# A change to a kernel

A Trainium2 kernel in raw Bass. Each change is traced through the code before it is run; then its result is given, and at the end why.

## The inputs

From the reference program:

~~~python
kernel_name = 'mk_gnn_preln_d1_gnn_r32_bc9a25'
~~~

The reference program's inputs, by name, type and shape:

~~~text
x: float32 [3125, 64]
src: int32 [53125]
dst: int32 [53125]
edge_attr_64: float32 [53125, 64]
L0_gnn_u: float32 [1, 16]
L0_gnn_W1a: float32 [128, 128]
L0_gnn_b1a: float32 [128]
L0_gnn_W1b: float32 [64, 128]
L0_gnn_b1b: float32 [64]
L0_gnn_W2a: float32 [128, 128]
L0_gnn_b2a: float32 [128]
L0_gnn_W2b: float32 [64, 128]
L0_gnn_b2b: float32 [64]
L0_gnn_Wr: float32 [64, 128]
L0_gnn_br: float32 [64]
~~~

## The kernel

This version passes the check below. Parts that the changes do not touch are left out, as marked.

~~~python
import math
from contextlib import ExitStack
import concourse.bass as bass
from concourse import mybir
ORDER = "OOOO" + "CO" * 8 + "O" * 7
TILE_A, TILE_B = 116, 115
def lane_edges(E):
    lanes, e = [], 0
    for kind in ORDER:
        for fill in (128,) * 16 if kind == "O" else (TILE_A, TILE_B) * 8:
            lanes += [e + p if p < fill and e + p < E else -1 for p in range(128)]
            e += fill
    assert e >= E
    return lanes
def gnn_layer(nc, x_chunks, x, src_cols, dst, dst_blocks, dst_cols, edges_T, w_early, w_late, out):
    f32, i32, bf16 = mybir.dt.float32, mybir.dt.int32, mybir.dt.bfloat16
    ALU, ACT, AX = mybir.AluOpType, mybir.ActivationFunctionType, mybir.AxisListType
    N, D = x.shape
    HID = 128
    EP = edges_T.shape[1]
    GE, BE, K = 1024, 512, 8
    NG, NBK, NP = EP // GE, EP // BE, EP // GE // 2
    E_REAL = 53125
    NB, BN = 25, 125
    NQ, PK = NB + 1, 2 * K
    WS, HB = 64, 256
# ... lines 27 to 29 left out
    UNIT, UNITS = TILE_A + TILE_B, K // 2
# ... lines 31 to 39 left out
    KT = [K] * NG
# ... lines 41 to 58 left out
    C = [math.ceil((expected(ph) + 4 * math.sqrt(expected(ph))) / 128) for ph in range(NPH)]
# ... lines 60 to 62 left out
    BEGIN = [sum(C[:ph]) * NB * 128 for ph in range(NPH)]
    SLOTS = sum(C) * NB * 128
    SPILL = 2 * GE * max(PAIRS)
    RW, SW = HID + 16, HID + 2
    MARK, ONE, DEST = HID, HID + 1, HID + 2
    HW = DEST + 1
# ... lines 69 to 72 left out
    C_CAP, C_BEGIN = CT * 128, CR * UNITS * 128
# ... lines 74 to 77 left out
    HR, PR = 2, 4
# ... lines 79 to 87 left out
    EB, DB, WB, PB = 3, 4, 2, 4
    TPR = 12
    BUSY = 20
    RR = 4
# ... lines 92 to 96 left out
        for b0 in range(0, NB, m):
# ... lines 98 to 103 left out
        kind, ph, b0, m = v
# ... lines 105 to 108 left out
    after = [[] for _ in range(NG)]
# ... lines 110 to 137 left out
    sum_no = {r: n for n, r in enumerate(r for r, v in enumerate(rounds) if v[0] == "sum")}
# ... lines 139 to 145 left out
        kind, ph, b0, m = rounds[r]
        return max([q for q in range(r) if rounds[q][0] == "sum" and rounds[q][2] < b0 + m and b0 < rounds[q][2] + rounds[q][3]],
                   default=None)
    with ExitStack() as ctx:
# ... lines 150 to 162 left out
        marks = sb("marks", [128, BN])
        bucket_row = sb("bucket_row", [128, NQ])
# ... lines 165 to 170 left out
        wc = sb("wc", [HID, HID])
# ... lines 172 to 186 left out
        zh = sb("zh", [HID, NB * BN])
# ... lines 188 to 201 left out
        eq_all = sb("eq", [128, 2, PK, NQ], bf16)
# ... lines 203 to 209 left out
        eo = sb("eo", [128, EB, GE])
        pw = sb("pw", [128, WB, KW, HID])
        pay = sb("pay", [128, PB, K, RW])
        rows = sb("rows", [128, RR, TPR, RW])
        oh2 = sb("oh2", [128, 2, TPR, BN])
# ... lines 215 to 227 left out
        unit_row = sb("unit_row", [128, K + 1, 2])
        unit_p = sb("unit_p", [128, 2])
        bucket_p = sb("bucket_p", [128, 1])
        steps = sb("steps", [UNITS * NB, 2, NB, PK + 1], bf16)
# ... lines 232 to 237 left out
        sbar = sb("sbar", [BN, 2, 3, HID])
        flat_pay2 = pay2[:].rearrange("p r u w -> p (r u w)")
        sbarT, zt, z1T = (flat_pay2[:, k * 6 * BN:(k + 1) * 6 * BN].rearrange("p (q n) -> p q n", q=2) for k in range(3))
# ... lines 241 to 243 left out
        proj_dram = nc.dram_tensor("proj_dram", (N, HID), f32, kind="Internal").ap()
        flat_rows = rows[:].rearrange("p r t w -> p (r t w)")
        NS = NB * (PK + 1)
# ... lines 247 to 249 left out
        pg = flat_rows[:, 3400:3400 + HID]
        s_ea = flat_rows[:, 3600:3600 + HID]
        s_miss = flat_rows[0:1, 3800:3800 + 3 * BN]
        s_onehot = pay[:].rearrange("p u k w -> p (u k w)")[:, 0:NB * BN].rearrange("p (b i) -> p b i", b=NB)
        dst_at = sb("dst_at", [128, 1], i32)
        dst_all = sb("dst_all", [128, NG * K], i32)
# ... lines 256 to 261 stand in the diff
            hTt="h_transposed", hTe="hT_evacuated",
            lane="lanes_made", ones="ones_row_set", pw="window_projected", pc="window_copied",
            wm="weights_combined", we="combined_evacuated",
            oh="onehot_made", H="hidden_made", rl="hidden_relu", H_half="first_half_hidden_made", rl_half="first_half_hidden_relu", pos="slots_ready",
            rc="row_counts", rk="ranks_made", rkd="ranks_moved_on", rkf="ranks_checked",
            bc="windows_checked", bt="check_transposed", ct="counts_transposed", bd="least_count",
            oh2="sum_onehot_made", ag="round_summed", tk="round_taken",
            xh="h_part_made", xhe="h_part_added", zh="z_h_made", zhe="z_h_evacuated",
            rec="reciprocal_counts", sb="mean_made", sT="mean_transposed", sTe="mean_T_evacuated", z="z_made", za="z_added", zr="z_relu",
            o="out_made", oe="out_added", out="out_stored", flag="flag_set")
        names.update(oha="onehot_made_by_scalar", ml="lanes_negated", sqo="distances_squared")
        S = {k: sem(v) for k, v in names.items()}
# ... lines 274 to 284 left out
        s_rows = [sem(f"regions_loaded_{u}") for u in range(RR)]
        L = {k: sem("slow_" + k) for k in ("dst", "ea", "pg", "H", "r", "hot", "use", "acc", "sums", "stage", "iota", "gate", "p", "pe", "pj",
                                           "mean", "meanT", "meanTe", "z", "za", "zr", "o", "oe", "step", "out")}
        def slow_acc(b):
            return bank[0:BN, 4 + b // 7, (b % 7) * 65:(b % 7) * 65 + 65]
        def region(ph, b, m):
            if ph == CH:
                first = C_BEGIN + b * C_CAP
                return pairs_dram[first:first + m * C_CAP, :].rearrange("(v p t) w -> p v (t w)", p=128, t=CT)
            first = BEGIN[ph] + b * C[ph] * 128
# ... lines 295 to 324 left out
        def _(sp):
# ... lines 326 to 332 left out
            def load_edges(g):
                if g >= EB:
                    sp.wait_ge(S["H"], g - EB + 1)
                sp.dma_start(eo[rest_half(g), g % EB, :], edges_T[:, g * GE:(g + 1) * GE]).then_inc(s_ea_in[g % EB], 16)
# ... lines 337 to 343 left out
            def load_edge_weights(u):
                sp.dma_start(pw[rest_half(u), u, :, :], w_early[WS + 1:WS + 1 + D, :].unsqueeze(1).to_broadcast((D, KW, HID))).then_inc(s_we[u], 16)
            def clear(ph, piece):
# ... lines 347 to 349 left out
                sp.dma_start(per[b0:b1, LEAST[ph]:, :].rearrange("b (p t) w -> p b (t w)", t=2),
                             zeros[0:n, 0:2 * RW].unsqueeze(1).to_broadcast((n, b1 - b0, 2 * RW))).then_inc(s_fill[ph], 16)
            def clear_chunks(piece):
                b0, b1 = CLEAR_PIECES[piece]
                per = pairs_dram[C_BEGIN:C_BEGIN + NB * C_CAP, :].rearrange("(b s) w -> b s w", b=NB)
                sp.dma_start(per[b0:b1, C_LEAST:, :].rearrange("b (p t) w -> p b (t w)", t=2),
                             zeros[0:C_ROOM // 2, :].unsqueeze(1).to_broadcast((C_ROOM // 2, b1 - b0, 4 * RW))).then_inc(s_cfill, 16)
# ... lines 357 to 364 left out
            sp.dma_start(hT[D:D + 1, ONES_EARLY:N].rearrange("o (a p) -> o a p", p=BN),
                         ones_row[:, 0:BN].unsqueeze(1).to_broadcast((1, (N - ONES_EARLY) // BN, BN))).then_inc(s_ones, 16)
# ... lines 367 to 382 left out
            def load_round(r):
# ... lines 384 to 392 left out
                if sum_no[r] >= RR:
                    sp.wait_ge(S["ag"], round_of[sum_no[r] - RR] + 1)
                sp.dma_start(round_tiles(r), region(ph, b0, m)).then_inc(s_rows[sum_no[r] % RR], 16)
# ... lines 396 to 427 left out
            with sp.If(is_bad > 0):
                for half in range(2):
                    with sp.Fori(0, NG * K) as t:
                        sp.wait_ge(L["use"], t + (half * NG * K + 1))
# ... lines 432 to 436 left out
        def _(pool):
# ... lines 438 to 453 left out
            count(bucket_row[:], [[1, NQ]], 0, 0).then_inc(S["const"], 1)
            G.memset(all_rows[:], 1.0).then_inc(S["const"], 1)
# ... lines 456 to 458 left out
            G.memset(base[:, :, NB:NQ], float(SLOTS + SPILL)).then_inc(S["id"], 1)
            pool.wait_ge(S["id"], 3)
            G.affine_select(out=below[:], in_=below[:], compare_op=ALU.is_gt, fill=0.0, base=0,
                            pattern=[[1, 128]], channel_multiplier=-1).then_inc(S["const"], 1)
            for n in range(1, len(RUNS) - 1):
                last = lanes_from(n)
            last.then_inc(S["lane"], 1)
            count(marks[:], [[1, BN]], 1, 0).then_inc(S["const"], 1)
# ... lines 467 to 471 left out
            for g in range(NG):
# ... lines 473 to 489 left out
                if g == 0:
                    pool.wait_ge(S["rl_half"], 1)
                else:
                    pool.wait_ge(S["rl"], g + 1)
                for k in range(KT[g]):
                    if g == 0 and k == K // 2:
                        pool.wait_ge(S["rl"], 1)
                    pool.indirect_dma_start(out=slots_dram[:, :], out_offset=bass.IndirectOffsetOnAxis(ap=pos_i[:, u, k:k + 1], axis=0),
                                            in_=pay[:, u, k, :], in_offset=None, bounds_check=None).then_inc(s_sc[u], 16)
            pool.wait_ge(S["flag"], 1)
            is_bad = pool.value_load(flag[0:1, 0:1], min_val=0, max_val=1)
            with pool.If(is_bad > 0):
# ... lines 502 to 504 left out
                for half in range(2):
                    with pool.Fori(0, NG * K) as t:
                        pool.wait_ge(L["stage"], t + (half * NG * K + 1))
# ... lines 508 to 511 left out
        def _(dve):
            V = nc.vector
            done = [0]
            def link(ins):
                done[0] += 1
                ins.then_inc(S["v"], 1)
                dve.wait_ge(S["v"], done[0])
# ... lines 519 to 525 left out
            def variance(part):
                b0, b1 = X_PARTS[part]
                dve.wait_ge(S["sq"], part + 1)
                link(V.tensor_reduce(stat[:, 1, b0:b1], ot[:, b0:b1, :], axis=AX.X, op=ALU.add))
                V.tensor_scalar(stat[:, 1, b0:b1], stat[:, 1, b0:b1], 1.0 / D, EPS, ALU.mult, ALU.add).then_inc(S["var"], 1)
            def make_h(part):
# ... lines 532 to 535 left out
                V.tensor_tensor(h[:, b0:b1, :], xc[:, b0:b1, :], stat[:, 3, b0:b1].unsqueeze(2).to_broadcast((BN, b1 - b0, D)),
# ... lines 537 to 540 left out
            V.memset(pay[:].rearrange("p u k w -> p (u k) w")[:, :, SW:RW], 0.0)
            V.memset(pay[:].rearrange("p u k w -> p (u k) w")[:, :, ONE:SW], 1.0).then_inc(S["pad"], 1)
# ... lines 543 to 546 left out
            link(V.tensor_scalar(lane[:, 0:RUNS[1], :], lane[:, 0:RUNS[1], :], 1.0 / PER_NODE, MAGIC, ALU.mult, ALU.add))
            link(V.tensor_scalar(lane[:, 0:RUNS[1], :], lane[:, 0:RUNS[1], :], -MAGIC, place[:], ALU.add, ALU.add))
            dve.wait_ge(s_src, 16)
            link(V.tensor_scalar(srci[:], src_in[:], 1.0 / NB, 0.5 / NB - 0.5, ALU.mult, ALU.add))
            make_h(0)
            link(V.tensor_scalar(srci[:], srci[:], MAGIC, -MAGIC, ALU.add, ALU.add))
            link(V.tensor_scalar(srci[:], srci[:], float(BN - 1), None, ALU.min))
            link(V.scalar_tensor_tensor(srcq[:], srci[:], -float(NB), src_in[:], ALU.mult, ALU.add))
            def ranks_a(j):
                i = O_PAIRS[j]
                q = srcq[:, 2 * i:2 * i + 2, :].rearrange("p g k -> p (g k)")
# ... lines 558 to 564 stand in the diff
                V.tensor_tensor(fours, twos_two[:, :, 0, :], twos_two[:, :, 1, :], ALU.add).then_inc(S["rc"], 1)
            def ranks_b(j):
                i = O_PAIRS[j]
                dve.wait_ge(S["rk"], j + 1)
                link(V.tensor_tensor(slot_t[:], RANK, eq_all[:, j % 2], ALU.mult))
                link(V.tensor_copy(row_carry[:], RANK_ALL[0:33, PK, :]))
                link(V.tensor_reduce(pos[:], slot_t[:], axis=AX.X, op=ALU.add))
                for v in (0, 1):
# ... lines 573 to 576 left out
                    V.tensor_copy(pay[:, u, :, MARK], mark[:, 2 * i + v, :])
                    V.tensor_copy(pos_i[:, u, :], pos[:, v * K:(v + 1) * K]).then_inc(S["pos"], 1)
# ... lines 579 to 588 left out
            def split_row(parts, row, unit, ready):
                link(V.tensor_scalar(parts[:], row[:], MAGIC * unit, -MAGIC * unit, ALU.add, ALU.add))
# ... lines 591 to 619 left out
            def chunk_rows(r):
# ... lines 621 to 623 left out
                V.tensor_tensor(eq_c[:], src_b[:].unsqueeze(1).to_broadcast((128, NB, PK)), bucket_bt[:], ALU.is_equal).then_inc(S["eqc"], 1)
            def unit_onehots(r):
# ... lines 626 to 635 left out
                for t in range(2):
                    k = K * (c % 2) + 2 * u + t
                    last = V.tensor_scalar(perm[:, n % PR, 256 * t:256 * t + 256], slot_no[0:TILE_A].rearrange("p h s -> p (h s)"),
                                           slot_x[0:TILE_A, c // 2 % 2, k:k + 1], None, ALU.is_equal)
                last.then_inc(S["ohp"], 1)
            def take_row_counts(r):
                dve.wait_ge(S["ag"], r + 1)
                V.tensor_scalar(rows_m[:], bank[0:UNITS * NB, 4 + r % 2, 0:2], 0.5 + 2.0 ** -10, MAGIC, ALU.mult, ALU.add).then_inc(S["tk"], 1)
                dve.wait_ge(S["tk"], taken_by[r])
                V.tensor_scalar(rows_b[:], rows_m[:].unsqueeze(2).to_broadcast((UNITS * NB, 2, 128)), -MAGIC, None, ALU.add).then_inc(S["rb"], 1)
            def take_chunk_ranks(r):
                kind, n, _, _ = rounds[r]
                W = bank[:, 4 + r % 2, 0:NB * (PK + 1)].rearrange("p (b t) -> p b t", t=PK + 1)
                dve.wait_ge(S["ag"], r + 1)
                link(V.tensor_copy(c_carry[:], W[0:33, :, PK]))
                V.scalar_tensor_tensor(picked[:], W[:, :, 0:PK], -MIDDLE, eq_c[:], ALU.add, ALU.mult).then_inc(S["tk"], 1)
                dve.wait_ge(S["tk"], taken_by[r])
                link(V.tensor_reduce(wx[:, 0, :], picked[:].rearrange("p b t -> p t b"), axis=AX.X, op=ALU.add))
                link(V.tensor_scalar(wx[:, 1, :], wx[:, 0, :], MAGIC * SCALE, -MAGIC * SCALE, ALU.add, ALU.add))
                link(V.tensor_tensor(slot_x[:, n % 2, :], wx[:, 0, :], wx[:, 1, :], ALU.subtract))
                link(V.scalar_tensor_tensor(dest_x[:, n % 2, :], slot_x[:, n % 2, :], SCALE / 2.0, wx[:, 1, :], ALU.mult, ALU.add))
# ... lines 657 to 662 left out
            def onehot(g):
                dve.wait_ge(s_dst[g % DB], 16 * (g // DB + 1))
                if g >= EB:
                    dve.wait_ge(S["H"], g - EB + 1)
                for a in range(-(-KT[g] * KW // K)):
                    p = node_half(g)
                    V.tensor_scalar(eo[p, g % EB, a * HB:(a + 1) * HB], dstb[p, g % DB // 2, a * HB:(a + 1) * HB], lane[p, g // 2, a:a + 1], None,
                                    ALU.is_equal).then_inc(S["oh"], 1)
            def hots(r):
# ... lines 672 to 675 left out
                    unit_onehots(r)
                if kind != "sum":
                    return
                if r >= 2:
# ... lines 680 to 687 stand in the diff
            taken = set()
            def take(r):
                kind, ph, b0, m = rounds[r]
                if r in taken:
                    return
                taken.add(r)
# ... lines 694 to 700 left out
                if kind == "sum":
# ... lines 702 to 705 left out
                    V.tensor_tensor(sums[:, b0:b0 + m, :], sums[:, b0:b0 + m, :], summed(r), ALU.add).then_inc(S["tk"], 1)
                elif kind == "h":
                    dve.wait_ge(s_xr, 16 * len(HALVES))
                    V.tensor_tensor(xr[:, b0:b0 + m, :], xr[:, b0:b0 + m, :], bank[0:BN, 4 + r % 2, 0:m * D].rearrange("p (b f) -> p b f", f=D),
                                    ALU.add).then_inc(S["tk"], 1)
                elif kind == "z":
                    V.tensor_scalar(zh[:, b0 * BN:(b0 + m) * BN], bank[:, 4 + r % 2, 0:m * BN], z_bias[:], None, ALU.add).then_inc(S["tk"], 1)
                else:
                    seen = bank[0:1, 4 + r % 2, 0:4 * NBK].rearrange("p (m a i v h) -> p m a v i h", m=2, a=2, v=2, h=2)
                    first = lane[0:1, :, :].rearrange("p i (h a) -> p a i h", a=2)
                    for a in range(2):
                        for v in range(2):
                            near = first[:, a]
                            V.tensor_tensor(beside[:, 0, v, a, :].rearrange("p (i h) -> p i h", h=2), seen[:, 0, a, v], near, ALU.subtract)
                            last = V.tensor_tensor(beside[:, 1, v, a, :].rearrange("p (i h) -> p i h", h=2), near, seen[:, 1, a, v], ALU.subtract)
                    last.then_inc(S["tk"], 1)
# ... lines 722 to 753 left out
            def check_windows():
                dve.wait_ge(s_chk, 16)
                V.memset(beside_by[:, 0:1], float(1 - WS))
                V.memset(beside_by[:, 1:2], float(1 - 2 * WS))
                V.memset(beside_by[:, 2:3], 0.0)
                V.memset(beside_by[:, 3:4], float(WS))
# ... lines 760 to 765 stand in the diff
                j = O_PAIRS.index(i) if i in O_PAIRS else None
                if i == 0:
                    link(V.tensor_scalar(mark[:], srci[:], 1.0, None, ALU.add))
                    V.memset(zeros[:, 2 * RW:], 0.0).then_inc(S["zero"], 1)
# ... lines 770 to 774 left out
                    center(1)
                    variance(1)
                    make_h(1)
                if i == 1:
                    center(2)
                    variance(2)
                    make_h(2)
                    V.memset(sums[:], 0.0).then_inc(S["sz"], 1)
                    late_lanes()
                    chunk_marks()
                if i == 2:
                    check_windows()
                    chunk_steps(0)
                if i == 3:
                    chunk_steps(1)
                rounds_after(2 * i)
# ... lines 791 to 804 left out
            V.tensor_reduce(stat[:, 0, 0:1], sums[:, :, MARK], axis=AX.X, op=ALU.min).then_inc(S["bc"], 1)
            def take_tail(q):
# ... lines 807 to 810 left out
                V.tensor_tensor(tot[:, q % 2, 0:m, :], sums[:, b0:b0 + m, :], summed(r), ALU.add).then_inc(S["tk"], 1)
                dve.wait_ge(S["tk"], taken_by[r])
                c = cnt[:, q % 2]
                link(V.tensor_scalar(c[:, 0:m, 0], tot[:, q % 2, 0:m, ONE], 1.0, None, ALU.max))
                V.reciprocal(c[:, 0:m, 1], c[:, 0:m, 0]).then_inc(S["rec"], 1)
            def add_z(q):
                r, b0, m = tails[q]
                n = m * BN
                dve.wait_ge(S["z"], q + 1)
                if q >= 2:
                    dve.wait_ge(S["zr"], q - 1)
                V.tensor_tensor(zt[:, q % 2, 0:n], bank[:, 2 + q % 2, 0:n], zh[:, b0 * BN:b0 * BN + n], ALU.add).then_inc(S["za"], 1)
            def add_out(q):
                r, b0, m = tails[q]
                dve.wait_ge(S["o"], q + 1)
                V.tensor_tensor(ot[:, b0:b0 + m, :], bank[0:BN, q % 2, 0:m * D].rearrange("p (v f) -> p v f", f=D),
                                xr[:, b0:b0 + m, :], ALU.add).then_inc(S["oe"], 1)
            for q in range(NJ + 3):
                if q + 1 < NJ:
# ... lines 830 to 832 left out
                if q == 1:
# ... lines 834 to 838 left out
                    V.tensor_copy(flag[:], bad[:, FIRST_BAD + 2:FIRST_BAD + 3]).then_inc(S["bd"], 1)
# ... lines 840 to 844 left out
            dve.wait_ge(S["bd"], 1)
# ... lines 846 to 848 left out
            with dve.If(is_bad > 0):
# ... lines 850 to 853 left out
                V.memset(s_row[:, MARK:SW], 1.0).then_inc(L["step"], 1)
                dve.wait_ge(L["step"], 1)
                dve.sem_inc(L["use"], 1)
                for half in range(2):
                    with dve.Fori(0, NG * K) as t:
                        dve.wait_ge(L["use"], t + (half * NG * K + 1))
                        V.tensor_copy(dst_at[:], dst_all[:, bass.ds(t, 1)]).then_inc(L["stage"], 1)
                        V.tensor_scalar(s_onehot[:].rearrange("p b i -> p (b i)"), node_row, src_flat[:, bass.ds(t, 1)], None,
                                        ALU.is_equal).then_inc(L["hot"], 1)
                    dve.wait_ge(L["use"], NG * K * (half + 1) + 1)
                    for b in range(NB):
                        last = V.tensor_copy(sums[:, b, half * 64:half * 64 + 65], slow_acc(b))
                    last.then_inc(L["sums"], 1)
# ... lines 867 to 872 left out
                for b in range(NB):
# ... lines 874 to 878 left out
                    V.tensor_scalar(sbar[:, 0, 0, :], sums[:, b, 0:HID], cnt[:, 0, 0, 2:3], None, ALU.mult).then_inc(L["mean"], 1)
                    dve.wait_ge(L["meanT"], b + 1)
                    V.tensor_copy(s_miss[:, 0:BN], bank[0:1, 1, 0:BN])
                    V.tensor_copy(sbarT[:, 0, 0:BN], bank[:, 0, 0:BN]).then_inc(L["meanTe"], 1)
                    dve.wait_ge(L["z"], b + 1)
                    V.tensor_tensor(zt[:, 0, 0:BN], bank[:, 2, 0:BN], zh[:, b * BN:(b + 1) * BN], ALU.add).then_inc(L["za"], 1)
                    dve.wait_ge(L["o"], b + 1)
                    V.tensor_tensor(ot[:, b, :], bank[0:BN, 3, 0:D], xr[:, b, :], ALU.add).then_inc(L["oe"], 1)
        @block.scalar
        def _(act):
            A = nc.scalar
            act.wait_ge(S["ones"], 1)
            A.activation(warm[:], place[0:1, :], ACT.Sqrt)
            def squares(part):
                b0, b1 = X_PARTS[part]
                act.wait_ge(S["xc"], part + 1)
                A.activation(ot[:, b0:b1, :], xc[:, b0:b1, :], ACT.Square).then_inc(S["sq"], 1)
                act.wait_ge(S["sq"], part + 1)
                A.activation(xc[:, b0:b1, :], xc[:, b0:b1, :], ACT.Relu).then_inc(S["rx"], 1)
            def deviation(part):
                b0, b1 = X_PARTS[part]
                act.wait_ge(S["var"], part + 1)
                A.activation(stat[:, 2, b0:b1], stat[:, 1, b0:b1], ACT.Sqrt).then_inc(S["sd"], 1)
            def evacuate_hT(part):
                for a in range(parts_after[part - 1] if part else 0, parts_after[part]):
                    b0, n = hT_parts[a]
                    act.wait_ge(S["hTt"], a + 1)
                    A.copy(hT[0:D, b0 * BN:(b0 + n) * BN], bank[0:D, 4 + a % 2, 0:n * BN]).then_inc(S["hTe"], 1)
            def copy_window(g):
                act.wait_ge(S["pw"], g // 2 + 1)
                if g >= WB:
                    act.wait_ge(S["H"], g - WB + 1)
                p = node_half(g)
                A.copy(pw[p, g % WB, :, :], bank[p, 7, :].rearrange("p (k h) -> p k h", h=HID)).then_inc(S["pc"], 1)
            def relu(g):
                act.wait_ge(S["H"], g + 1)
                b = 2 * (g % 2)
                if g in C_GROUPS:
                    c = C_GROUPS.index(g)
                    if c >= HR:
                        act.wait_ge(S["ag"], last_perm[c - HR] + 1)
                    target = hid[:, c % HR, :, 0:HID]
                else:
                    n = O_GROUPS.index(g)
                    u = n % PB
                    if n >= PB:
                        act.wait_ge(s_sc[u], scatters_of(u, n))
                    target = pay[:, u, 0:KT[g], 0:HID]
                A.activation(target, bank[:, b:b + 2, :].rearrange("p b (k h) -> p (b k) h", h=HID)[:, 0:KT[g], :], ACT.Relu).then_inc(S["rl"], 1)
            def onehot(g):
                act.wait_ge(s_dst[g % DB], 16 * (g // DB + 1))
                act.wait_ge(S["H"], g - EB + 1)
                if g == ACT_FROM:
                    act.wait_ge(S["ml"], 1)
                    act.wait_ge(S["oh"], KW * ACT_FROM)
                p = node_half(g)
                for half in range(-(-KT[g] * 2 // K)):
                    for a in range(half * KW // 2, (half + 1) * KW // 2):
                        last = A.activation(eo[p, g % EB, a * HB:(a + 1) * HB], dstb[p, g % DB // 2, a * HB:(a + 1) * HB], ACT.Square,
                                            bias=minus_lane[p, g // 2, a:a + 1])
                    last.then_inc(S["sqo"], 1)
                    act.wait_ge(S["sqo"], 2 * (g - ACT_FROM) + half + 1)
                    e = eo[p, g % EB, half * GE // 2:(half + 1) * GE // 2]
                    A.activation(e, e, ACT.Relu, scale=-1.0, bias=one[p, :]).then_inc(S["oha"], 1)
            def copy_unit(r):
                g, c, u = unit_of(r)
                if u == 0 and c >= CR:
                    act.wait_ge(s_sc2[c % CR], chunk_scatters_of(c % CR, c))
                act.wait_ge(S["ag"], r + 1)
                A.copy(pay2[:, c % CR, u, :].rearrange("p (h w) -> p h w", w=RW)[:, :, 0:HW],
                       bank[:, 4 + r % 2, 0:2 * HW].rearrange("p (h w) -> p h w", w=HW)).then_inc(S["ak"], 1)
            def relu_first_group():
                act.wait_ge(S["H_half"], 1)
                A.activation(pay[:, 0, 0:K // 2, 0:HID], bank[:, 0, :].rearrange("p (k h) -> p k h", h=HID), ACT.Relu).then_inc(S["rl_half"], 1)
                act.wait_ge(S["H"], 1)
                A.activation(pay[:, 0, K // 2:K, 0:HID], bank[:, 1, :].rearrange("p (k h) -> p k h", h=HID), ACT.Relu).then_inc(S["rl"], 1)
            def late_weights():
                act.wait_ge(S["wm"], 1)
                A.copy(wc[:], bank[:, 4, 0:HID])
                A.copy(w2r[:], bank[:, 4, 128:128 + D])
                A.activation(z_bias[:], bank[:, 4, 192:193], ACT.Identity, bias=b2a)
                A.activation(v_row[:], bank[0:1, 4, 320:320 + HID], ACT.Identity, scale=-1.0)
                A.copy(wl[D:D + 1, 576:576 + D], bank[D:D + 1, 4, 256:256 + D]).then_inc(S["we"], 1)
                act.wait_ge(S["we"], 1)
            squares(0)
            deviation(0)
            evacuate_hT(0)
            copy_window(0)
            copy_window(1)
            relu_first_group()
            relu(1)
            squares(1)
            deviation(1)
            evacuate_hT(1)
            copy_window(2)
            copy_window(3)
            relu(2)
# ... lines 976 to 978 left out
            for g in range(3, NG):
                relu(g)
# ... lines 981 to 991 left out
            def mean(q):
# ... lines 993 to 996 left out
                for v in range(m):
                    last = A.activation(sbar[:, q % 2, v, :], tot[:, q % 2, v, 0:HID], ACT.Copy, scale=cnt[:, q % 2, v, 1:2])
                last.then_inc(S["sb"], 1)
            def mean_T(q):
# ... lines 1001 to 1004 left out
                A.copy(sbarT[:, q % 2, 0:m * BN], bank[:, 7, 0:m * BN]).then_inc(S["sTe"], 1)
            def relu_z(q):
                r, b0, m = tails[q]
                act.wait_ge(S["za"], q + 1)
                if q >= 2:
                    act.wait_ge(S["o"], q - 1)
                A.activation(z1T[:, q % 2, 0:m * BN], zt[:, q % 2, 0:m * BN], ACT.Relu).then_inc(S["zr"], 1)
# ... lines 1012 to 1020 left out
            with act.If(is_bad > 0):
                act.dma_start(dst_all[:], dst_cols).then_inc(L["dst"], 16)
                for b in range(NB):
                    act.wait_ge(L["p"], b + 1)
                    A.copy(pst[:, b, :], bank[0:BN, b % 2, 0:HID]).then_inc(L["pe"], 1)
                act.wait_ge(L["pe"], NB)
                act.dma_start(proj_dram.rearrange("(j p) h -> p j h", p=BN), pst[:]).then_inc(L["pj"], 16)
                for half in range(2):
                    with act.Fori(0, NG * K) as t:
                        act.wait_ge(L["H"], t + (half * NG * K + 1))
                        A.activation(s_row[:, 0:HID], bank[:, 0, 0:HID], ACT.Relu).then_inc(L["r"], 1)
                for b in range(NB):
                    act.wait_ge(L["za"], b + 1)
                    A.activation(z1T[:, 0, 0:BN], zt[:, 0, 0:BN], ACT.Relu).then_inc(L["zr"], 1)
        @block.tensor
        def _(pe):
            T = nc.tensor
            I = ident
            pe.wait_ge(S["id"], 2)
            def transpose_h(part):
                pe.wait_ge(S["h"], part + 1)
                for a in range(parts_after[part - 1] if part else 0, parts_after[part]):
# ... lines 1043 to 1045 left out
                    for v in range(n):
                        last = T.transpose(bank[0:D, 4 + a % 2, v * BN:(v + 1) * BN], h[:, b0 + v, :], I[0:BN, 0:BN])
                    last.then_inc(S["hTt"], 1)
            def project_windows(i):
# ... lines 1050 to 1058 left out
                for c in range(KW):
                    n0 = PAD_L + window(i, c)
                    last = T.matmul(bank[:, 7, c * HID:(c + 1) * HID], hT_all[:, n0:n0 + 2 * WS], we_in[0:D + 1, :], start=True, stop=True,
                                    skip_group_check=True)
                last.then_inc(S["pw"], 1)
            def ranks_from(j):
# ... lines 1065 to 1069 left out
                else:
                    pe.wait_ge(S["rkd"], j - sum(b <= j for b in STARTS[1:]))
                    T.matmul(RANK_ALL, two_rows[:], row_parts[:].unsqueeze(1).to_broadcast((33, PK + 1, NQ)), start=True, stop=True, skip_group_check=True)
            pe.wait_ge(S["ones"], 3)
            pe.wait_ge(S["const"], 3)
# ... lines 1075 to 1080 left out
            def ranks_before(j):
                eq, twos, fours = eq_all[:, j % 2], twos_all[:, j % 2], fours_all[:, j % 2]
                pe.wait_ge(S["rc"], j + 1)
                count_on(RANK, below[:], eq)
                count_on(RANK.rearrange("p (m s) b -> p m s b", s=2)[:, :, 1, :], all_rows[:], eq.rearrange("p (m s) b -> p m s b", s=2)[:, :, 0, :])
                count_on(RANK.rearrange("p (f t s) b -> p f t s b", t=2, s=2)[:, :, 1, :, :], all_rows[:],
                         twos.rearrange("p (f t) b -> p f t b", t=2)[:, :, 0, :].unsqueeze(2).to_broadcast((128, PK // 4, 2, NQ)))
                for f in range(PK // 4):
                    last = count_on(RANK_ALL[:, 4 * f + 4:PK + 1, :], all_rows[:], fours[:, f:f + 1, :].to_broadcast((128, PK - 4 * f - 3, NQ)))
                last.then_inc(S["rk"], 1)
            def hidden(g):
                u = g % EB
                if g < WB:
                    pe.wait_ge(s_we[g], 16)
                pe.wait_ge(s_ea_in[u], 16 * (g // EB + 1))
                pe.wait_ge(S["pc"], g + 1)
                if g >= 2:
                    pe.wait_ge(S["rl"], g - 1)
                for k in range(KT[g]):
                    a = k // (K // KW)
                    if k % (K // KW) == 0:
                        if g < ACT_FROM:
                            pe.wait_ge(S["oh"], KW * g + a + 1)
                        else:
                            pe.wait_ge(S["oha"], 2 * (g - ACT_FROM) + a // 2 + 1)
                    last = T.matmul(bank[:, 2 * (g % 2) + k // 4, (k % 4) * HID:(k % 4 + 1) * HID], eo[:, u, k * 128:(k + 1) * 128],
                                    pw[:, g % WB, a, :], start=True, stop=True, skip_group_check=True)
                    if g == 0 and k == K // 2 - 1:
                        last.then_inc(S["H_half"], 1)
                last.then_inc(S["H"], 1)
            def sum_round(r):
                kind, ph, b0, m = rounds[r]
                if r == 0:
                    pe.wait_ge(S["we"], 1)
                if r >= 2 and rounds[r - 2][0] == "perm":
# ... lines 1116 to 1119 left out
                if kind == "sum":
                    pe.wait_ge(S["oh2"], sum_no[r] + 1)
                    for v in range(m):
                        for t in range(TB[ph]):
                            n = v * TB[ph] + t
                            last = T.matmul(o[0:BN, v * SW:(v + 1) * SW], oh2[:, r % 2, n, :], rows[:, sum_no[r] % RR, n, 0:SW],
                                            start=(t == 0), stop=(t == TB[ph] - 1), skip_group_check=True)
                elif kind == "perm":
# ... lines 1128 to 1130 left out
                    pe.wait_ge(S["rl"], g + 1)
                    for side in range(2):
                        for t, n in enumerate((TILE_A, TILE_B)):
                            last = T.matmul(o[:, side * HW:(side + 1) * HW], perm[0:n, perm_no[r] % PR, 256 * t + 128 * side:256 * t + 128 * side + 128],
                                            hid[0:n, c % HR, 2 * u + t, 0:HW], start=(t == 0), stop=(t == 1), skip_group_check=True)
                elif kind == "ccount":
                    pe.wait_ge(S["eqc"], ph + 1)
                    tiles = eq_c[:].rearrange("p b (u q t) -> p q t (b u)", q=2, t=2)
                    for q in range(2):
                        for t in range(2):
                            last = T.matmul(o[0:UNITS * NB, q:q + 1], tiles[:, q, t], all_rows[:, 0:1], start=(t == 0), stop=(t == 1),
                                            skip_group_check=True)
                elif kind == "crank":
                    pe.wait_ge(S["rb"], ph + 1)
                    pe.wait_ge(S["cw"], ph + 1)
                    W = o[:, 0:NB * (PK + 1)].rearrange("p (b t) -> p b t", t=PK + 1)
# ... lines 1147 to 1150 left out
                    for q in range(2):
                        last = count_on(W, rows_b[:, q, :], steps[:, q])
                elif kind == "h":
                    for v in range(m):
                        last = T.matmul(o[0:BN, v * D:(v + 1) * D], hT_bucket[:, b0 + v, :], wrh_bias, start=True, stop=True,
                                        skip_group_check=True)
                elif kind == "z":
                    last = T.matmul(o[:, 0:m * BN].rearrange("p (b i) -> p b i", i=BN), w2a_h, hT_bucket[0:D, b0:b0 + m, :],
                                    start=True, stop=True, skip_group_check=True)
                else:
                    pe.wait_ge(S["bc"], 1)
                    for a in range(4):
                        last = T.transpose(o[0:1, a * NBK:(a + 1) * NBK], col_stat[:, a // 2, a % 2:a % 2 + 1], I[0:NBK, 0:NBK])
                last.then_inc(S["ag"], 1)
            ranks_before(0)
            for i in range(NP):
                j = O_PAIRS.index(i) if i in O_PAIRS else None
                for g in (2 * i, 2 * i + 1):
# ... lines 1169 to 1179 left out
                    if g == 6:
                        pe.wait_ge(s_w[1], 16)
                        pe.wait_ge(S["hTe"], len(hT_parts))
                        T.matmul(bank[:, 4, 0:HID], w1b, w2a_r, start=True, stop=True, skip_group_check=True)
                        T.matmul(bank[:, 4, 128:128 + D], w2b, wrz, start=True, stop=True, skip_group_check=True)
                        T.matmul(bank[:, 4, 192:193], w2a_r, b1b, start=True, stop=True, skip_group_check=True)
                        T.matmul(bank[0:1, 4, 320:320 + HID], b1b, w2a_r, start=True, stop=True, skip_group_check=True)
# ... lines 1187 to 1192 left out
            pe.wait_ge(S["rl"], NG)
            for v in range(BUSY):
                T.transpose(bank[:, 0, 0:128], ident[:], I[:])
            def transposes(q):
# ... lines 1197 to 1202 left out
                for v in range(m):
                    last = T.transpose(bank[:, 7, v * BN:(v + 1) * BN], sbar[:, q % 2, v, :], I[0:BN, 0:BN])
                last.then_inc(S["sT"], 1)
            def z1(q):
                r, b0, m = tails[q]
                pe.wait_ge(S["sTe"], q + 1)
                if q == 0:
                    pe.wait_ge(S["rl"], NG)
                if q >= 2:
                    pe.wait_ge(S["za"], q - 1)
                T.matmul(bank[:, 2 + q % 2, 0:m * BN], wc[:], sbarT[:, q % 2, 0:m * BN], start=True, stop=True).then_inc(S["z"], 1)
            def outs(q):
                r, b0, m = tails[q]
                pe.wait_ge(S["zr"], q + 1)
                if q >= 2:
                    pe.wait_ge(S["oe"], q - 1)
                for v in range(m):
                    last = T.matmul(bank[0:BN, q % 2, v * D:(v + 1) * D], z1T[:, q % 2, v * BN:(v + 1) * BN], w2r[:], start=True, stop=True,
                                    skip_group_check=True)
                last.then_inc(S["o"], 1)
# ... lines 1223 to 1237 left out
            with pe.If(is_bad > 0):
                for b in range(NB):
                    if b >= 2:
                        pe.wait_ge(L["pe"], b - 1)
                    T.matmul(bank[0:BN, b % 2, 0:HID], hT[:, b * BN:(b + 1) * BN], we_in[0:D + 1, :], start=True, stop=True).then_inc(L["p"], 1)
                pe.wait_ge(L["pe"], NB)
                for half in range(2):
                    def slow_tile(t, first):
                        pe.wait_ge(L["ea"], t * 16 + (half * NG * K * 16 + 16))
                        pe.wait_ge(L["pg"], t * 16 + (half * NG * K * 16 + 16))
                        T.matmul(bank[:, 0, 0:HID], s_ea[WS:128, :], pw[WS:128, 0, 0, :], start=True, stop=False, skip_group_check=True)
                        T.matmul(bank[:, 0, 0:HID], I[:], pg, start=False, stop=True, skip_group_check=True).then_inc(L["H"], 1)
                        pe.wait_ge(L["r"], t + (half * NG * K + 1))
                        pe.wait_ge(L["hot"], t + (half * NG * K + 1))
                        for b in range(NB):
                            last = T.matmul(slow_acc(b), s_onehot[:, b, :], s_row[:, half * 64:half * 64 + 65], start=(first and b % 7 == 0),
                                            stop=False, skip_group_check=True)
                        last.then_inc(L["use"], 1)
# ... lines 1256 to 1269 left out
def kernel(**inputs):
# ... lines 1271 to 1276 left out
    N, D = x.shape
# ... lines 1278 to 1312 left out
~~~

## The check

Each version is built for the chip and then run in the instruction-level simulator with its race detector on. The run must end, and the outputs must be finite and agree with the reference within bounds. A version can fail by a data race, a semaphore race, a deadlock, NaN or inf, wrong values, a read of memory that it has not written, or a refusal by the build. The simulator fills memory that was never written with NaN and refuses most reads of bytes that still belong to an earlier tile. The race detector takes semaphore waits and drains, with what follows from them, as order. Queue order serves between TensorE's matmuls and transposes, except in the row-tile case below; on another engine it does not order a compute instruction's write after an earlier compute instruction's read, whatever the distance. It also counts as data races, when nothing orders them, two engines on one PSUM bank and 32-partition quadrant, reads included; two matmuls from different row tiles of one tiling mode into one bank and quadrant; and two Pool instructions in which different Q7 cores both read or both write the same 16 partitions, the cores being counted from each operand's start partition. A wait on an engine's compute instruction covers its earlier compute instructions. Most reads of SBUF or PSUM bytes last written under another tensor's name are refused, padding included.

## Change 1, to the kernel above

~~~diff
--- before.py
+++ after.py
@@ -256,6 +256,9 @@
         bank = ctx.enter_context(nc.psum_tensor("bank", [128, 8, 512], f32))
         RANK_ALL = bank[:, 6, 0:(PK + 1) * NQ].rearrange("p (k b) -> p k b", b=NQ)
         RANK = RANK_ALL[:, 0:PK, :]
+        row_marks = bank[:, 6, 512 - 2 * TPR:512].rearrange("p (v t) -> p v t", v=2)
+        buckets_near = bank[:, 6, 512 - 2 * TPR - NQ:512 - 2 * TPR]
+        assert (PK + 1) * NQ + NQ + 2 * TPR <= 512
         names = dict(
             hp="hT_margins_zeroed", sz="sums_zeroed", eqc="chunk_buckets_compared", rb="chunk_rows_counted", cw="chunk_rows_moved_on", hm="hidden_marks_set", ohp="unit_onehots_made", ak="unit_copied", posc="chunk_rows_ready", late="chunk_constants_made", zero="zeros_made", pad="row_ends_set", id="identity_made", const="constants_made", v="vector_step",
             xc="x_centered", sq="squares", var="variance_made", sd="deviation", rx="relu_of_centered", h="h_made",
@@ -558,7 +561,7 @@
                 eq, twos, fours = eq_all[:, j % 2], twos_all[:, j % 2], fours_all[:, j % 2]
                 if j >= 2:
                     dve.wait_ge(S["rk"], j - 1)
-                link(V.tensor_tensor(eq, q.unsqueeze(2).to_broadcast((128, PK, NQ)), bucket_row[:].unsqueeze(1).to_broadcast((128, PK, NQ)), ALU.is_equal))
+                link(V.tensor_tensor(eq, q.unsqueeze(2).to_broadcast((128, PK, NQ)), buckets_near.unsqueeze(1).to_broadcast((128, PK, NQ)), ALU.is_equal))
                 eq_two = eq.rearrange("p (m s) b -> p m s b", s=2)
                 link(V.tensor_tensor(twos, eq_two[:, :, 0, :], eq_two[:, :, 1, :], ALU.add))
                 twos_two = twos.rearrange("p (m s) b -> p m s b", s=2)
@@ -680,8 +683,9 @@
                     dve.wait_ge(S["ag"], r - 1)
                 dve.wait_ge(s_rows[sum_no[r] % RR], loads_of_ring(r))
                 n = m * TB[ph]
+                link(V.tensor_copy(row_marks[:, r % 2, 0:n], rows[:, sum_no[r] % RR, 0:n, MARK]))
                 V.tensor_tensor(oh2[:, r % 2, 0:n, :], marks[:].unsqueeze(1).to_broadcast((128, n, BN)),
-                                rows[:, sum_no[r] % RR, 0:n, MARK:ONE].to_broadcast((128, n, BN)), ALU.is_equal).then_inc(S["oh2"], 1)
+                                row_marks[:, r % 2, 0:n].unsqueeze(2).to_broadcast((128, n, BN)), ALU.is_equal).then_inc(S["oh2"], 1)
             def summed(r):
                 kind, ph, b0, m = rounds[r]
                 return bank[0:BN, 4 + r % 2, 0:m * SW].rearrange("p (v w) -> p v w", w=SW)
@@ -760,6 +764,7 @@
                 V.tensor_reduce(col_stat[:, 0, :], cols_in[:], axis=AX.X, op=ALU.max)
                 V.tensor_reduce(col_stat[:, 1, :], cols_in[:], axis=AX.X, op=ALU.min).then_inc(S["bc"], 1)
             dve.wait_ge(S["const"], 2)
+            link(V.tensor_copy(buckets_near, bucket_row[:]))
             ranks_a(0)
             onehot(0)
             for i in range(NP):
~~~

### Trace

1. The hunks in order.
 - Names: `row_marks` and `buckets_near` become views of PSUM bank 6, beside `RANK_ALL`, with an assert on columns.
 - `ranks_a`: the `is_equal` that makes `eq` reads `buckets_near` (bank 6) instead of SBUF `bucket_row`.
 - `hots`: a linked `tensor_copy` puts the MARK column of `rows` into `row_marks[:, r % 2, 0:n]`; the `oh2` comparison then reads it.
 - Before `ranks_a(0)`: a linked copy of `bucket_row` into `buckets_near`.
 No semaphore is added; the links raise only `S["v"]`.

2. Do the columns overlap? K = 8, so PK = 16; NB = 25, so NQ = 26. `RANK_ALL` takes 17 * 26 = 442 columns, 0 to 441. With TPR = 12, `row_marks` is 488 to 511 and `buckets_near` is 462 to 487. The sum 442 + 26 + 24 = 492 satisfies the assert. The bytes are disjoint, but all three views lie in the one 2 KiB bank and on all 128 partitions, so in all four quadrants.

3. Are the operands legal? Each comparison has one PSUM input, the other being SBUF `q` or `marks`, and the outputs are in SBUF. The PSUM writes are fp32, given the f32 default that `bank`, `rows` and `bucket_row` appear to share. `n` is at most TPR, as `oh2` is sized by it. No build refusal is seen here.

4. Are the bytes written before they are read? `bucket_row` is the count that raises `S["const"]`, before the memset that raises it again; the DVE waits `dve.wait_ge(S["const"], 2)` ahead of the new copy. The copy is linked, so `ranks_a(0)` reads finished data. In `hots`, the copy follows the `s_rows` wait and is linked before `oh2` reads it.

5. Could a rank matmul with start=True destroy the constants? The Trainium skill's PSUM page states that such a matmul clears the written bits of the whole bank and quadrants, not the data. Columns 462 to 511 are not in any printed matmul's output, so the values survive.

6. Is the reuse of `row_marks[:, r % 2]` ordered? For successive sum rounds r, r+1, r+2, the link in `hots(r+1)` waits on a DVE instruction after `oh2` of r, which covers that read before r+2 writes. With another kind of round between, the printed `ag` wait `r - 1` follows `sum_round(r - 2)`, which itself waited on `oh2`. This closes.

7. Who else touches bank 6 while the DVE does? TensorE writes it in `ranks_from` (`T.matmul(RANK_ALL, ...)`) and in `ranks_before` (`count_on(RANK, ...)`, four groups of counts). Before the change the DVE touched bank 6 in `ranks_b`, behind `dve.wait_ge(S["rk"], j + 1)`. The new accesses lie elsewhere.
 Take `ranks_a(j)`: its wait is `if j >= 2: dve.wait_ge(S["rk"], j - 1)`. For j = 2 that is rk >= 1, so only `ranks_before(0)` is covered. `ranks_before(1)` needs just rc >= 2, given by `ranks_a(1)`, so by these waits it may be writing bank 6 as `ranks_a(2)` reads columns 462 to 487. The two-deep `eq_all[:, j % 2]` would allow that overlap. The calls inside the pair loop are left out, so whether `ranks_b(1)` stands between is not shown.

8. Now `hots(r)`. Its printed waits are on `ag` at r - 1 and on `s_rows`; neither names `rk`. After `ranks_a(j)` raises `rc`, TensorE may run `ranks_before(j)`, while the DVE goes on to one-hots and round work before it waits for `rk`. TensorE's side waits on `rc` alone there, not on `oh2` or `v`. So a `row_marks` write or read in that span meets the matmuls in bank 6. At j = 0 the window before `ranks_a(0)` is similar: `ranks_from` needs no `rc` in its printed branch, but its first call is left out. A middle pair has the same shape as j = 2; after the last pair the rank matmuls have ended.

9. Does disjointness of columns excuse it? The PSUM page says that a TensorE write and a VectorE read or write on one bank and quadrant collide even at different addresses. The check counts the same pair as a race when nothing orders it.

10. Weighing: space, legality, initialisation and values hold. The fault is bank 6 shared between TensorE's rank counts and the DVE's new reads and writes, with `rc`, a one-sided signal, and an `rk` wait one turn late. The unseen call order could narrow one window, but `hots` has no rank waits. The forecast is a data race as a PSUM bank conflict.

Verdict before the run: it fails with a data race (chance of passing: 5 in 100).

### Result

The version failed with a data race.

~~~text
PsumBankConflict: PSUM bank conflict (core 0): DVE WRITE(bank) and the earlier PE WRITE(bank) both use PSUM bank 6, partitions 0-31, and nothing orders them: the earlier instruction is PE instruction #1 and engine DVE is only synchronized with PE instructions through #0.
Prior Instruction I-5265 :  PE Matmult wait:S[constants_made]>=3 out=[dt.float32@bank_set+3072:[[4096, 128], [1, 442]]] in=[dt.float32@base_set:[[156, 1], [0, 17], [1, 26]], dt.float32@ones_row_set:[[128, 1], [1, 128]]] start_tensor_calc=True stop_tensor_calc=True tile_size=(32, 128) tile_position=(0, 0) 
Current Instruction I-1841 : DVE TensorCopy wait:S[constants_made]>=2 out=[dt.float32@bank_set+3534:[[4096, 128], [1, 26]]] in=[dt.float32@bucket_row_set:[[26, 128], [1, 26]]]  update:S[vector_step]++1
~~~

## Trying a fix

Steps 7 to 9 found it. I-5265, the 442-column rank matmul waiting on constants_made>=3, and I-1841, the 26-column copy into `buckets_near`, share bank 6, partitions 0-31. `ranks_a` and `hots` repeat the slip. Bucket reads return to SBUF; `row_marks` moves to its round's bank, idle then.

~~~diff
--- before.py
+++ after.py
@@ -257,7 +257,6 @@
         RANK_ALL = bank[:, 6, 0:(PK + 1) * NQ].rearrange("p (k b) -> p k b", b=NQ)
         RANK = RANK_ALL[:, 0:PK, :]
-        row_marks = bank[:, 6, 512 - 2 * TPR:512].rearrange("p (v t) -> p v t", v=2)
-        buckets_near = bank[:, 6, 512 - 2 * TPR - NQ:512 - 2 * TPR]
-        assert (PK + 1) * NQ + NQ + 2 * TPR <= 512
+        row_marks = bank[:, 4:6, 512 - TPR:512]
+        assert NB * (PK + 1) + TPR <= 512
         names = dict(
             hp="hT_margins_zeroed", sz="sums_zeroed", eqc="chunk_buckets_compared", rb="chunk_rows_counted", cw="chunk_rows_moved_on", hm="hidden_marks_set", ohp="unit_onehots_made", ak="unit_copied", posc="chunk_rows_ready", late="chunk_constants_made", zero="zeros_made", pad="row_ends_set", id="identity_made", const="constants_made", v="vector_step",
@@ -562,5 +561,5 @@
                 if j >= 2:
                     dve.wait_ge(S["rk"], j - 1)
-                link(V.tensor_tensor(eq, q.unsqueeze(2).to_broadcast((128, PK, NQ)), buckets_near.unsqueeze(1).to_broadcast((128, PK, NQ)), ALU.is_equal))
+                link(V.tensor_tensor(eq, q.unsqueeze(2).to_broadcast((128, PK, NQ)), bucket_row[:].unsqueeze(1).to_broadcast((128, PK, NQ)), ALU.is_equal))
                 eq_two = eq.rearrange("p (m s) b -> p m s b", s=2)
                 link(V.tensor_tensor(twos, eq_two[:, :, 0, :], eq_two[:, :, 1, :], ALU.add))
@@ -682,4 +681,8 @@
                 if r >= 2:
                     dve.wait_ge(S["ag"], r - 1)
+                if r >= 2 and rounds[r - 2][0] == "perm":
+                    dve.wait_ge(S["ak"], perm_no[r - 2] + 1)
+                if r >= 2 and rounds[r - 2][0] == "h" and rounds[r - 2][3] * D > 512 - TPR:
+                    dve.wait_ge(S["tk"], taken_by[r - 2])
                 dve.wait_ge(s_rows[sum_no[r] % RR], loads_of_ring(r))
                 n = m * TB[ph]
@@ -765,5 +768,4 @@
                 V.tensor_reduce(col_stat[:, 1, :], cols_in[:], axis=AX.X, op=ALU.min).then_inc(S["bc"], 1)
             dve.wait_ge(S["const"], 2)
-            link(V.tensor_copy(buckets_near, bucket_row[:]))
             ranks_a(0)
             onehot(0)
~~~

The `ag` wait puts PE's round r - 2 before the new write, `oh2` puts round r after the read, and the `ak` wait clears ScalarE's copy of a perm round. Twelve columns from 500 lie beyond sum (390), crank (425) and a four-bucket z (500). An h round may reach them, hence the `tk` wait. The main risk is a deadlock or an untaken result, since the order of calls is left out; a pass is somewhat likelier than not. Chance of passing: 66 in 100.

The patched version passed the check.

The pass confirms that the rank matmuls no longer meet an unordered DVE access; it was not run on a chip. The patch removes the reported pair by giving up `buckets_near`, so `ranks_a` reads SBUF again; only the `row_marks` half of the change stays in PSUM, in other banks and with added waits in `hots`. No run tested the `ak` and `tk` waits alone. The bucket counts are set on left-out lines, but 500 and 390 are the widest z and sum that fit in a bank of 512 columns. "idle then" guesses at call order: for r below 2 the printed lines of `hots` hold no wait on the earlier use of banks 4 and 5.

## Why change 1 failed

The deciding rule comes from the check and the message: two engines on one PSUM bank and quadrant need an order, even at disjoint columns. Before the change `bucket_row` and the marks were read from SBUF, and the printed DVE reads of the ranks in bank 6 stood behind `rk`.

A chip could be harmed: the Trainium skill's PSUM page says such accesses, if they meet in time, raise `PSUM_COLLISION` and mostly drop the vector write. Whether they meet is not run.

The trace in hindsight. Step 2 placed all three views in bank 6, and step 9 gave the rule that decided it. The reported pair appears only as a side remark in step 8, "At j = 0 the window before `ranks_a(0)` is similar"; the trace leaned on `ranks_a(2)` and `hots` instead. So "Steps 7 to 9 found it" in the try claims too much. Those later windows rest on left-out calls and no run settles them, so "`ranks_a` and `hots` repeat the slip" is not shown for them either. The patched version has neither: `buckets_near` is gone and `row_marks` is in banks 4 and 5. Steps 2, 7 and 9 hold in their numbers and rule, though step 7's list of the users of bank 6 leaves out the slow path, where `slow_acc(b)` for b from 14 to 20 lies in that bank. The result settles the doubt about the first rank matmul: it is unordered with the initial copy.

To carry over. When an operand is moved into spare columns of a PSUM bank, check every access, the copy that fills it included, for order against each other engine's use of that bank and quadrant; disjoint columns do not suffice.
